# A change to a kernel

A Trainium2 kernel in raw Bass. Each change is traced through the code before it is run; then its result is given, and at the end why.

## The inputs

From the reference program:

~~~python
kernel_name = 'mk_lm_tower_d2_tok_ids256_r4_7c9a2e'
~~~

The reference program's inputs, by name, type and shape:

~~~text
x: int32 [64, 256]
L0_tok_emb_table: float32 [256, 64]
L0_tok_W1: float32 [64, 128]
L0_tok_b1: float32 [64]
L0_tok_W2: float32 [64, 64]
L0_tok_b2: float32 [64]
L0_tok_gamma: float32 [64]
L0_tok_beta: float32 [64]
L0_attn_x_mix: float32 [6, 64]
L0_attn_W_r: float32 [64, 64]
L0_attn_W_k: float32 [64, 64]
L0_attn_W_v: float32 [64, 64]
L0_attn_W_o: float32 [64, 64]
L0_attn_A_w: float32 [64, 64]
L0_attn_B_w: float32 [64, 64]
L0_attn_b_w: float32 [64]
L0_attn_A_a: float32 [64, 64]
L0_attn_B_a: float32 [64, 64]
L0_attn_b_a: float32 [64]
L0_attn_A_g: float32 [64, 128]
L0_attn_B_g: float32 [128, 64]
L0_attn_k_k: float32 [64]
L0_attn_k_a: float32 [64]
L0_attn_r_k: float32 [64]
L0_attn_gn_w: float32 [64]
L0_attn_gn_b: float32 [64]
L0_ffn_gamma: float32 [64]
L0_ffn_beta: float32 [64]
L0_ffn_Wr: float32 [64, 8]
L0_ffn_br: float32 [8]
L0_ffn_W1: float32 [8, 64, 128]
L0_ffn_b1: float32 [8, 128]
L0_ffn_W2: float32 [8, 128, 64]
L0_ffn_b2: float32 [8, 64]
L1_attn_qkv_w: float32 [64, 192]
L1_attn_qkv_b: float32 [192]
L1_attn_proj_w: float32 [64, 64]
L1_attn_proj_b: float32 [64]
L1_ffn_W_gat: float32 [64, 16]
L1_ffn_att_src: float32 [4, 4]
L1_ffn_att_dst: float32 [4, 4]
L1_ffn_b_gat: float32 [16]
L1_ffn_ln_gamma: float32 [16]
L1_ffn_ln_beta: float32 [16]
L1_ffn_W1: float32 [4, 64, 128]
L1_ffn_b1: float32 [4, 128]
L1_ffn_W2: float32 [4, 128, 64]
L1_ffn_b2: float32 [4, 64]
L1_ffn_edge_index: int32 [2, 262144]
~~~

## The kernel

This version passes the check below. Parts that the changes do not touch are left out, as marked.

~~~python
from contextlib import ExitStack
import numpy as np
import concourse.bass as bass
from concourse import mybir
ALU=mybir.AluOpType; ACT=mybir.ActivationFunctionType; AX=mybir.AxisListType
F32=mybir.dt.float32; I32=mybir.dt.int32; U32=mybir.dt.uint32; BF16=mybir.dt.bfloat16
P=128; D=64; M=16384; NT=M//P; EPS=1e-5
HALVES=[(0,slice(0,D)),(1,slice(D,P))]
GI=16
AI=32
T=256; C=64; NC=T//C; LANES=2; ITERS=64//2//LANES
DECAY=-0.6065306597126334
PE_STEPS="xg h0 proj glin vtok zz ss BKt At gtk bon G1 G2 L p2 x2 p4 x4 p8 x8 EE MKV E2 Z0 Z1 W W1T Sp0 O0 U1 Sp1 O1 U2 Sp2 O2 U3 O3 yT wo".split()
ACT_STEPS="h0s xs V th za sgt tw ta sq e1 e2 e3 lnk rn BKs Ats gts bons p2s p4s p8s EEs MKVs E2s Z0s W1Ts S1 S2 S3 Os osq lnv rstd yTs".split()
DVE_STEPS="oneh sg w cs cm a kq ssm kn A R b0 B t1 kp K rk g1 g2 l o d1 d2 d4 d8 Z1 W U1 U2 U3 mu oc var on gw gb bv ob og h".split()
COLS="b_w b_a k_k k_a r_k mr mw mk mv ma mg b_w2 b_a2 nk_a".split()
A_STEPS=dict(pe="xT qkv sc PT pv oT pj".split(), act="xs xTs q ex PTs oTs".split(), dve="kb vb mx sb sm rc on h".split())
G_STEPS=dict(pe="xT hg".split(), act="xs xTs hgs".split(), dve="ms rs md rd".split())
Y_STEPS=dict(pe=["h0","h1","y0","h2","y1","h3","y2","y3"], act=[f"g{e}" for e in range(4)], dve=["b0","b1"])
NE=262144; EC=NE//P
RC=EC
CW=64; NCH=RC//CW; NB=3; FPC=2
OOB=float(1<<20)
BIG=1e30
ROW=24
KBIAS=0x20000000
LOC=11; XL=7
class Lane:
    def __init__(self,banks,pe,act,dve,first):
        self.ps=banks; self.pe=pe; self.act=act; self.dve=dve; self.first=first
def merge_at(j,half):
    start=sum(14+i for i in range(1,j))
    return (start+1+(half*(1+j)))%2
def network():
    steps=[("x",1<<b,1<<lv if lv<LOC else 0) for lv in range(1,LOC+1) for b in range(lv-1,-1,-1)]
    for j in range(1,XL+1):
        steps+=[("sign",j,0),("move",2*j-1,0)]+[("x",16<<b,0) for b in range(j-1,-1,-1)]
        steps+=[("move",2*j,0)]+[("x",1<<b,0) for b in range(LOC-1,-1,-1)]
    return steps
def prog(nc, x, embT_d, w1T_d, tb1_d, w2T_d, rows_d, proj_d, wv_d, ag_d, lora_d, bg_d, wo_d, cols_d,
         gam_d, wr_d, br_d, w1_d, b1_d, w2_d, b2_d, qkv_d, proj1_d, wg_d, att_d, lw1_d, lb1_d, lw2_d, lb2_d, fin_d, edges, out):
    with ExitStack() as ctx:
        sb=lambda n,s,d=F32: ctx.enter_context(nc.sbuf_tensor(n,s,d))
        pt=lambda n,s,d=F32: ctx.enter_context(nc.psum_tensor(n,s,d))
        sem=lambda n: ctx.enter_context(nc.semaphore(n))
        dram=lambda n,s,d=F32: nc.dram_tensor(n,s,d,kind="Internal").ap()
        xTd=dram("xT_d",(32*D,512)); tbl=dram("node_table",(M,ROW)); yd=dram("expert_out",(M,4*D))
        keys_d=dram("sorted_keys",(NE,)); sort_d=dram("sort_exchange",(NE,)); piv_d=dram("row_pivots",(P,RC//64)); first_d=dram("row_firsts",(P,))
        ep_d=dram("end_positions",(M+1,)); ad_e=dram("edge_dst_terms",(NE,4)); gates_d=dram("gate_rows",(4,8,8,512)); sums_d=dram("sums_sorted",(NE,ROW))
        H=sb("h_res",[P,NT,D]); ident=sb("ident",[P,P]); ones_f=sb("ones_f",[P,P])
        A0=0; C0=12164; D0=31620; TOTAL=42300; S0=TOTAL-2*RC
        arena=sb("arena",[P,TOTAL])
        def bump(off,end):
            at=[off]
            def take(shape,dt=F32):
                n=int(np.prod(shape)); n=n if dt!=BF16 else (n+1)//2
                v=arena[:,at[0]:at[0]+n]; at[0]+=n
                assert at[0]<=end,(at[0],end)
                if dt!=F32: v=v.bitcast(dt)
                if len(shape)==2: v=v.rearrange("p (a b) -> p a b",b=shape[1])
                if len(shape)==3: v=v.rearrange("p (a b c) -> p a b c",b=shape[1],c=shape[2])
                return v
            take.at=at
            return take
        PS=[pt(f"bank{k}",[P,512]) for k in range(8)]
        zero_b=sb("zero_b",[P,P],BF16); rowp_f=sb("rowp_f",[P,1]); rowp_i=sb("rowp_i",[P,1],I32); rowbase=sb("rowbase",[P,1])
        sgn_i=sb("sign_bits",[P,8],I32); sgn=sb("signs",[P,8]); sgm=sb("sign_changes",[P,8])
        thr=sb("node_thresholds",[P,NT],I32); frow=sb("row_firsts_all",[P,P]); piv=sb("pivots",[P,RC//64]); prevk=sb("previous_row_last",[P,1])
        r1=sb("search_a",[P,NT]); r2=sb("search_b",[P,NT]); r3=sb("search_c",[P,NT]); idx1=sb("pivot_row_idx",[P,NT],I32); idx2=sb("key_block_idx",[P,NT],I32)
        endp=sb("end_pos",[P,NT]); startp=sb("start_pos",[P,NT]); none_=sb("no_edges",[P,NT]); sidx=sb("start_idx",[P,NT],I32); eidx=sb("end_idx",[P,NT],I32)
        zrow=sb("zero_word",[1,1]); rowk=sb("row_flags",[P,8]); rowi=sb("row_ints",[P,8],I32); fidx=sb("first_end_idx",[P,1],I32); didx=sb("first_dst_idx",[P,1],I32)
        sorting=bump(S0,TOTAL); K=[sorting([RC]),sorting([RC])]
        late=bump(A0,C0); gidx=late([RC],I32); cont=late([RC]); neg=late([RC]); nodeG=late([NT,ROW]); esf=late([NT,4])
        rowx=late([3,20]); crow=late([2,20]); fixr=late([ROW]); fixw=late([2,4]); dst0=late([ROW]); cT=late([5,P]); cM=late([P+1]); cS=late([P+1]); zfill=bump(11400,C0)([512])
        land2=bump(D0,TOTAL)([NT,32]); land3=bump(A0,C0)([NT,64]); same=bump(3*RC,C0)([RC])
        strm=bump(C0,D0); adx=strm([RC,4]); rch=strm([NB*CW,ROW]).rearrange("p (s c) f -> p s c f",s=NB)
        ee=strm([CW,4]); mm_=strm([CW+1,4]); xe=strm([2*CW,4]).rearrange("p (k c) f -> p k c f",k=2); carry=strm([2,ROW])
        s_ld=sem("edges_loaded"); s_const=sem("constants_ready"); s_v=sem("dve_step"); s_key=sem("keys_ready")
        s_sd=sem("sort_block_ready"); s_st=sem("sort_block_stored"); s_sl=sem("sort_block_loaded")
        s_ks=sem("keys_stored"); s_fr=sem("row_firsts_loaded"); s_i2=sem("search_indices_ready"); s_l2=sem("pivots_gathered"); s_l3=sem("blocks_gathered")
        s_eps=sem("end_positions_ready"); s_ep=sem("end_positions_stored"); s_epl=sem("start_positions_loaded"); s_zf=sem("zeros_for_terms_ready"); s_zs=sem("terms_zeroed")
        s_gi=sem("gather_indices_ready"); s_ads=sem("dst_terms_scattered"); s_adl=sem("dst_terms_loaded"); s_d0=sem("first_dst_gathered")
        s_gat=[sem(f"gathered_{k}") for k in range(NB)]; s_sum=sem("sums_ready"); s_sst=[sem(f"sums_stored_{k}") for k in range(NB)]
        s_xa=sem("exp_arguments_ready"); s_xd=sem("exp_done"); s_ct=sem("carry_ready"); s_cp=sem("carry_transposed"); s_ca=sem("carry_exp_arguments"); s_ce=sem("carry_exp_done")
        s_fg=sem("first_ends_gathered"); s_fw2=sem("first_ends_ready"); s_fs=sem("first_ends_scattered"); s_eg=[sem(f"ends_gathered_{g}") for g in range(NT//32)]
        s_na=sem("node_exp_arguments"); s_ne=sem("node_exp_done")
        front=bump(A0,S0)
        raw=front([4,P]); wx=front([4,P]); ws=front([4,P])
        vraw=front([D]); vx=front([D]); vs=front([D])
        graw=front([2,P]); gx=front([2,P]); gsf=front([2,P])
        lora=front([2,P]); bg=front([D]); wo=front([2,D])
        cols=front([len(COLS)]); rows=front([5,D])
        onesblk=front([P])
        tab=front([2,2*D]); tm=front([2,D]); tst=front([4])
        embT=front([256])[0:D]; w1T=front([D])[0:D]; w2T=front([D])[0:D]; tb1=front([1])[0:D]; hT=front([256])[0:D]
        mg1=front([2,D]); mg2=front([2,D]); ml=front([2,D]); i64=front([D])
        blk=front([D])[0:D]; mrep=front([6,D])[0:D]
        flag=front([T]); ip_i=front([2],I32); ip=front([2])
        jb_i=front([D],I32)[0:D]; pb_i=front([1],I32)[0:D]; pb_f=front([1])[0:D]; lnb=front([2])
        s_tv=sem("table_variance")
        early=bump(front.at[0],S0); dst_i=early([EC],I32); src_i=early([EC],I32)
        L=[]
        for l in range(LANES):
            B=Lane(PS[4*l:4*l+4],sem(f"pe_step_{l}"),sem(f"act_step_{l}"),sem(f"dve_step_{l}"),1); L.append(B)
            B.ld=sem(f"tokens_loaded_{l}"); B.tk=front([512],I32)
            B.oneh=front([2,512]); B.x=front([257]); B.h0=front([4,D]); B.th=front([T]); B.za=front([T])
            B.sg=front([2,T]); B.w=front([T]); B.a=front([T]); B.cs=front([T]); B.e1=front([T])
            B.e2=front([T]); B.e3=front([T]); B.kq=front([T]); B.kp=front([T])
            B.rk=front([T]); B.b0=front([T]); B.AR=front([4,2,D]); B.B=front([T]); B.K=front([T]); B.V=front([4,D])
            B.gt=front([4,D]); B.bon=front([4]); B.BK=front([2,4,D]); B.YA=front([4,2,D]); B.g1=front([4,2,D])
            B.g2=front([4,2,D]); B.lo=front([2,4,D]); B.pp=front([2,4,D]); B.p4=front([2,4,D]); B.p8=front([4,D])
            B.dta=front([4,D]); B.dtb=front([4,D]); B.EE=front([2,4,D]); B.E2=front([4,D]); B.Z0=front([4,2,D])
            B.Z1=front([4,2,D]); B.Wy=front([4,2,D]); B.W1T=front([4,D]); B.U=front([4,D]); B.S=front([4,D])
            B.O=front([4,D]); B.oc=front([4,D]); B.osq=front([4,D]); B.st=front([4,4]); B.yT=front([T])
            B.sq=B.osq.rearrange("p c d -> p (c d)"); B.rn=B.yT; B.cm=B.O.rearrange("p c d -> p (c d)")
        s_w=sem("weights_loaded"); s_c=sem("masks_ready"); s_cb=sem("masks_copied"); s_prep=sem("weights_ready");
        s_t=sem("table_matmul"); s_ta=sem("table_act"); s_tt=sem("table_ready"); s_out=sem("out_stored"); s_z=sem("zeros_ready"); s_g=sem("pool_chain")
        col=lambda n: cols[:,COLS.index(n):COLS.index(n)+1]
        STEPS=dict(pe=PE_STEPS,act=ACT_STEPS,dve=DVE_STEPS)
        def mk(eng,me):
            def wait(l,i,*names):
                for e,st,sm in (("pe",PE_STEPS,L[l].pe),("act",ACT_STEPS,L[l].act),("dve",DVE_STEPS,L[l].dve)):
                    at=[st.index(nm.split(":")[1]) for nm in names if nm.split(":")[0]==e]
                    if at: eng.wait_ge(sm,i*len(st)+max(at)+(2 if e=="dve" else 1))
                if me=="pe": nc.tensor.ldweights(zero_b[:,:],tile_position=(0,0))
            return wait
        def c4(t): return t.rearrange("p (c t) -> p c t",c=4)
        halves=HALVES
        s_mc=sem("layer_masks_ready")
        con=bump(D0+4400,S0)
        fgam=con([2]); fwr=con([8]); fbr=con([8]); fw1=con([8,P]); fb1=con([8]); fw2=con([8,D]); fb2=con([D]); i2=con([D])
        con2=bump(D0+5130,S0)
        aw=con2([3*D]); ap=con2([D]); hmask=con2([8]); vmask=con2([2])
        gw=con2([16]); gatt=con2([2,16]); lw1=con2([4,P]); lb1=con2([4]); lw2=con2([4,D]); lb2=con2([4,D])
        iot=sb("iota8",[P,8]); iot_i=sb("iota8_i",[P,8],I32); mk_i=sb("mask_iota",[P,2],I32); mkf=sb("mask_iota_f",[P,2])
        eps=sb("eps",[P,1])
        xn=bump(C0,D0)([NT,D])
        sq=bump(C0+8192,D0)([NT,D])
        lst=sb("ln_stat",[P,4,NT])
        s_la=sem("norm_to_act"); s_lb=sem("norm_from_act"); s_lc=sem("norm_log")
        def lanes(pref,n,banks,first=0):
            return [Lane(PS[l*banks:(l+1)*banks],sem(f"{pref}_pe_{l}"),sem(f"{pref}_act_{l}"),sem(f"{pref}_dve_{l}"),first) for l in range(n)]
        big=bump(A0,C0); xTa=big([NT//2,P])
        GB=bump(C0+8192,D0)([2,3,512])
        take=bump(C0+8192,D0)
        GC=NT//2; lgs=take([GC,8]); t8=take([GC,8]); q0=take([GC,8]); q1=take([GC,8]); lg2=take([GC,8])
        m1=take([GC]); m2=take([GC]); i1=take([GC]); dd0=take([GC]); w12=take([2,GC]); iom=take([8]); pm_i=take([1],I32); pm=take([1])
        wfa=take([NT+4,8]); gT=take([8,512])
        FL=[]
        for l in range(2):
            B=Lane(PS[4*l:4*l+4],None,None,None,0); FL.append(B)
            B.hT=big([3,512]); B.hS=take([2,512]); B.oT=take([512])
            B.h,B.y,B.bk=(sem(f"ffn0_{n}_{l}") for n in ("hidden","summed","turned_back")); B.g=[sem(f"ffn0_gates_loaded_{l}_{q}") for q in range(3)]
            B.ge,B.ev,B.mu,B.ha=(sem(f"ffn0_{n}_{l}") for n in ("gelu","sum_copied","gated","added"))
        s_xn=sem("ffn0_norm_half"); s_xt=sem("ffn0_turned"); s_xs=sem("ffn0_turned_copied"); s_lg=sem("ffn0_logits"); s_gd=sem("ffn0_gate_difference"); s_gt=sem("ffn0_gate_tanh")
        s_gw=sem("ffn0_gates"); s_wt=sem("ffn0_gates_turned"); s_ws=sem("ffn0_gates_copied"); s_fc=sem("ffn0_constants"); s_gs=sem("gate_rows_stored"); NK=NT//8
        AL=lanes("attn1",4,2,first=1); take=bump(C0+8192,D0)
        for B in AL:
            B.xs=take([D]); B.xT=take([P]); B.Q=take([P]); B.K=take([8,D]); B.V=take([2,D]); B.E=take([8,D])
            B.PT=take([4,P]); B.mx=take([8]); B.rs=take([8]); B.o=take([D]); B.oT=take([P])
        GL=lanes("gat",2,4,first=1); take=bump(C0+8192,D0)
        for B in GL:
            B.xs=take([4,D]); B.xT=take([512]); B.tm=take([4,16])
        YL=lanes("ffn1",2,4,first=1); take=bump(D0,D0+5130)
        for B in YL:
            B.xT=take([512]); B.hT=take([2,512]); B.ys=take([2,512])
        s_xst=[sem("xT_stored_0"),sem("xT_stored_1")]; s_tst=[sem("table_stored_0"),sem("table_stored_1")]
        s_xld=[sem("xT_loaded_0"),sem("xT_loaded_1")]; s_yst=[[sem(f"y{q}_stored_{l}") for l in range(2)] for q in range(2)]
        s_fw=sem("layer0_weights_loaded"); s_w2=sem("layer1_weights_loaded"); s_one=sem("ones_rows_ready")
# ... lines 170 to 187 left out
        ends=bump(C0+8192+NB*CW*ROW+2048,D0)([NT,ROW])
        fy=bump(S0,TOTAL); yb=[fy([8,4*D]),fy([8,4*D])]
        s_th=sem("gate_difference_ready"); s_tw=sem("gate_tanh_ready"); s_yl=[sem("y_loaded_0"),sem("y_loaded_1")]; s_yu=sem("y_used"); s_fn=sem("tokens_ready"); s_fv=sem("final_variance"); s_fl=sem("final_log"); s_fr2=sem("final_rstd")
        s_fin=sem("final_rows_loaded"); s_ya=sem("y_added")
# ... lines 192 to 197 left out
        def _(sp):
# ... lines 199 to 248 left out
            with sp.Fori(0,GI) as i:
                for l in range(2):
                    need(sp,GL[l],G_STEPS,i,"act:xTs")
                    sp.dma_start(x4[:,bass.ds(i*2+l,1),:],GL[l].xT[0:D].unsqueeze(1)).then_inc(s_xst[l],16)
                    need(sp,GL[l],G_STEPS,i,"dve:rd")
                    sp.dma_start(t4[:,bass.ds((i*2+l)*4,4),:],nodeG[:,bass.ds((i*2+l)*4,4),:]).then_inc(s_tst[l],16)
# ... lines 255 to 257 left out
                for l in range(2):
                    if i: need(sp,YL[l],Y_STEPS,i-1,"pe:h3")
                    sp.dma_start(YL[l].xT[0:D].unsqueeze(1),x4[:,i*2+l:i*2+l+1,:]).then_inc(s_xld[l],16)
            def y_store(i):
                for q in range(2):
                    for l in range(2):
                        need(sp,YL[l],Y_STEPS,i,f"dve:b{q}")
                        sp.dma_start(y4[:,(i*2+l)*4:(i*2+l)*4+4,q,:],four(YL[l].ys[:,q,:])).then_inc(s_yst[q][l],16)
            y_load(0)
            sp.wait_ge(s_ads,16*NT)
            sp.dma_start(adx,ad_e.rearrange("(p c) f -> p c f",p=P)).then_inc(s_adl,16)
            for j in range(NCH):
                for i in range(FPC*j,min(FPC*j+FPC,GI)):
                    if i+1<GI: y_load(i+1)
                    y_store(i)
                sp.wait_ge(s_sum,j+1)
                sp.dma_start(sums3[:,j*CW:(j+1)*CW,:],rch[:,j%NB,:,:]).then_inc(s_sst[j%NB],16)
            for q in range(2):
                for l in range(2): sp.wait_ge(s_yst[q][l],16*GI)
            yv=yd.rearrange("(n p) f -> p n f",p=P)
            def y_in(i,first):
                for b in range(2):
                    if not first: sp.wait_ge(s_yu,2*i+b-1)
                    sp.dma_start(yb[b],yv[:,bass.ds((i*2+b)*8,8),:]).then_inc(s_yl[b],16)
            y_in(0,True)
            with sp.Fori(1,NT//16) as i:
                y_in(i,False)
            sp.wait_ge(s_fn,1)
            sp.dma_start(out.rearrange("(n p) f -> p n f",p=P), H[:,:,:]).then_inc(s_out,16)
            sp.wait_ge(s_out,16)
        @block.gpsimd
        def _(pool):
            G=nc.gpsimd; n=[0]
            def lk(ins):
                n[0]+=1; ins.then_inc(s_g,1); pool.wait_ge(s_g,n[0])
            lk(G.iota(rowp_i[:,:], pattern=[[0,1]], base=0, channel_multiplier=1))
            lk(G.iota(sgn_i[:,:], pattern=[[0,8]], base=0, channel_multiplier=1))
            lk(G.iota(thr[:,:], pattern=[[P,NT]], base=1, channel_multiplier=1))
            lk(G.memset(zrow[:,:],0.0)); lk(G.memset(prevk[:,:],0.0))
            G.memset(zero_b[:,:],0.0).then_inc(s_const,1)
            pool.wait_ge(s_const,1)
            lk(G.iota(iot_i[:,:],pattern=[[1,8]],base=0,channel_multiplier=0))
            lk(G.iota(mk_i[:,:],pattern=[[0,2]],base=0,channel_multiplier=1))
            G.memset(ones_f[:,:],1.0).then_inc(s_mc,1)
            pool.wait_ge(s_mc,1)
            lk(G.memset(raw[:,:,:],0.0))
            lk(G.memset(graw[:,:,:],0.0)); lk(G.memset(wo[:,:,:],0.0)); G.memset(lora[:,:,:],0.0).then_inc(s_z,1)
            pool.wait_ge(s_z,1)
            lk(G.iota(ip_i[:,:],pattern=[[P,2]],base=0,channel_multiplier=1))
            lk(G.memset(onesblk[:,:],0.0));
            lk(G.memset(flag[:,:],1.0))
            lk(G.memset(onesblk[0:D,0:D],1.0)); lk(G.memset(onesblk[D:P,D:P],1.0))
            lk(G.memset(flag.rearrange("p (c t) -> p c t",c=NC)[:,:,0:1],0.0))
            aff=lambda o,pat,mult,base,op: G.affine_select(out=o,in_=ones_f[0:o.shape[0],0:64] if len(o.shape)==2 and o.shape[1]==64 else ones_f[:,:],compare_op=op,fill=0.0,base=base,pattern=pat,channel_multiplier=mult)
            lk(aff(ident[:,:],[[1,P]],-1,0,ALU.is_equal))
            lk(aff(mrep[:,0,:],[[1,D]],-1,0,ALU.is_gt))
            lk(aff(mrep[:,1,:],[[1,D]],-1,0,ALU.is_ge))
            lk(aff(mrep[:,2,:],[[-1,D]],1,0,ALU.is_gt))
            lk(G.iota(jb_i[:,:],pattern=[[1,4],[0,16]],base=0,channel_multiplier=0))
            G.iota(pb_i[:,:],pattern=[[0,1]],base=0,channel_multiplier=1).then_inc(s_c,1)
            pool.wait_ge(s_c,1)
            for l in range(LANES): pool.wait_ge(L[l].ld,16*(ITERS+1))
            for l in range(LANES): pool.wait_ge(L[l].dve,ITERS*len(DVE_STEPS)+1); pool.wait_ge(L[l].pe,ITERS*len(PE_STEPS)); pool.wait_ge(L[l].act,ITERS*len(ACT_STEPS))
            G.memset(zfill,0.0).then_inc(s_zf,1)
            pool.wait_ge(s_i2,1)
            for t in range(NT):
                G.indirect_dma_start(out=land2[:,t,:],out_offset=None,in_=piv_d,in_offset=bass.IndirectOffsetOnAxis(ap=idx1[:,t:t+1],axis=0)).then_inc(s_l2,16)
            pool.wait_ge(s_i2,2)
            for t in range(NT):
                G.indirect_dma_start(out=land3[:,t,:],out_offset=None,in_=keysb,in_offset=bass.IndirectOffsetOnAxis(ap=idx2[:,t:t+1],axis=0)).then_inc(s_l3,16)
            pool.wait_ge(s_gi,1); pool.wait_ge(s_zs,16)
            for i in range(GI):
                for l in range(2):
                    need(pool,GL[l],G_STEPS,i,"dve:rd")
                    for t in range((i*2+l)*4,(i*2+l)*4+4):
                        G.indirect_dma_start(out=ad_e,out_offset=bass.IndirectOffsetOnAxis(ap=sidx[:,t:t+1],axis=0),
                            in_=nodeG[:,t,20:24],in_offset=None,bounds_check=NE-1,oob_is_err=False).then_inc(s_ads,16)
            ended(pool,GL,G_STEPS,GI)
            for l in range(2): pool.wait_ge(s_tst[l],16*GI)
            G.indirect_dma_start(out=dst0,out_offset=None,in_=tbl,in_offset=bass.IndirectOffsetOnAxis(ap=didx[:,0:1],axis=0)).then_inc(s_d0,16)
# ... lines 338 to 343 stand in the diff
            G.indirect_dma_start(out=fixr,out_offset=None,in_=sums_d,in_offset=bass.IndirectOffsetOnAxis(ap=fidx[:,0:1],axis=0)).then_inc(s_fg,16)
            pool.wait_ge(s_fw2,1)
            G.indirect_dma_start(out=sums_d,out_offset=bass.IndirectOffsetOnAxis(ap=fidx[:,0:1],axis=0),in_=fixr,in_offset=None).then_inc(s_fs,16)
            pool.wait_ge(s_fs,16)
            for t in range(NT):
                G.indirect_dma_start(out=ends[:,t,:],out_offset=None,in_=sums_d,in_offset=bass.IndirectOffsetOnAxis(ap=eidx[:,t:t+1],axis=0)).then_inc(s_eg[t//GT],16)
        @block.tensor
        def _(pe):
            mm=lambda o,a,b,st=True,sp_=True: nc.tensor.matmul(o,a,b,start=st,stop=sp_,skip_group_check=True)
            ps0=L[0].ps
            pe.wait_ge(s_w,16*16)
            mm(ps0[0][0:D,0:256],w1T[:,:],embT[:,:]).then_inc(s_t,1)
            pe.wait_ge(s_ta,1)
            for v in range(2):
                r=mm(ps0[1][:,v*D:(v+1)*D],hT[:,v*P:(v+1)*P],w2T[:,:])
            r.then_inc(s_t,1)
            pe.wait_ge(s_tt,1)
            pe.wait_ge(s_c,1)
            wait=mk(pe,"pe")
            def it(i):
                def step(fn):
                    for l in range(LANES):
                        B=L[l]
                        r=fn(l,B,lambda *n: wait(l,i,*n))
                        r.then_inc(B.pe,1)
                def xg(l,B,w):
                    w("dve:oneh")
                    for h,s in halves:
                        for v in range(2):
                            r=mm(B.ps[0][s,0:T],tab[:,v,0:D],B.oneh[:,v,h*T:(h+1)*T],v==0,v==1)
                    return r
                step(xg)
                def h0(l,B,w):
                    for t in range(4):
                        for v in range(2):
                            r=mm(B.ps[1][:,t*D:(t+1)*D],B.oneh[:,v,t*P:(t+1)*P],tab[:,v,D:2*D],v==0,v==1)
                    return r
                step(h0)
                def proj(l,B,w):
                    w("act:xs")
                    for q in range(4):
                        o=B.ps[q//2][:,(q%2)*T:(q%2+1)*T]
                        mm(o,wx[:,q,:],B.x[:,1:257],True,False); r=mm(o,ws[:,q,:],B.x[:,0:256],False,True)
                    return r
                step(proj)
                def glin(l,B,w):
                    for h,s in halves:
                        o=B.ps[2][:,h*T:(h+1)*T]
                        mm(o,gx[:,h,:],B.x[:,1:257],True,False); r=mm(o,gsf[:,h,:],B.x[:,0:256],False,True)
                    return r
                step(glin)
                def vtok(l,B,w):
                    for c in range(4):
                        for h,s in halves:
                            o=B.ps[3][s,c*D:(c+1)*D]
                            mm(o,B.x[s,1+c*D:1+c*D+D],vx[s,:],True,False); r=mm(o,B.x[s,c*D:c*D+D],vs[s,:],False,True)
                    return r
                step(vtok)
                def zz(l,B,w):
                    w("act:th","act:za")
                    mm(B.ps[1][:,0:T],lora[:,0,:],B.th[:,:]); return mm(B.ps[1][:,T:2*T],lora[:,1,:],B.za[:,:])
                step(zz)
                def ss(l,B,w):
                    w("act:sq","act:sgt")
                    return mm(B.ps[2][:,0:T],onesblk[:,:],B.sq[:,:])
                step(ss)
                def each(o,a,b,l,B):
                    for c in range(4):
                        for h,s in halves:
                            r=mm(o(c)[s],a(c)[s],b(c)[s])
                    return r
                def BKt(l,B,w):
                    w("act:tw","act:ta","dve:B","dve:K")
                    each(lambda c:B.ps[1][:,c*D:(c+1)*D],lambda c:B.B[:,c*D:(c+1)*D],lambda c:idh,l,B)
                    return each(lambda c:B.ps[1][:,T+c*D:T+(c+1)*D],lambda c:B.K[:,c*D:(c+1)*D],lambda c:idh,l,B)
                step(BKt)
                def At(l,B,w):
                    w("act:V","dve:A")
                    return each(lambda c:B.ps[3][:,c*D:(c+1)*D],lambda c:B.AR[:,c,0,:],lambda c:idh,l,B)
                step(At)
                def gtk(l,B,w):
                    w("dve:sg","dve:ssm")
# ... lines 426 to 663 left out
        def _(act):
# ... lines 665 to 676 left out
            def it(i):
# ... lines 678 to 682 left out
                for l in range(LANES):
                    wait(l,i,"dve:oneh")
                    act.dma_start(L[l].tk[:,:],xr[bass.ds((i+1)*LANES+l,1),:].broadcast_to((P,512))).then_inc(L[l].ld,16)
# ... lines 686 to 756 left out
            with act.Fori(0,AI) as i:
# ... lines 758 to 761 left out
                def xs(B,l):
                    return A.copy(B.xs.unsqueeze(1),xn[:,bass.ds(i*4+l,1),:])
# ... lines 764 to 773 left out
            def gat(i,first):
# ... lines 775 to 778 left out
                step(lambda B,l:A.copy(B.xs,xn[:,bass.ds((i*2+l)*4,4),:]))
# ... lines 780 to 783 left out
                def hgs(B,l):
                    return A.copy(nodeG[:,bass.ds((i*2+l)*4,4),0:16],B.ps[1][:,0:D].rearrange("p (t f) -> p t f",t=4))
# ... lines 786 to 813 left out
        def _(dve):
# ... lines 815 to 930 left out
            def it(i):
# ... lines 932 to 982 left out
                step(lambda B,l:V.tensor_tensor(H[:,bass.ds((i*LANES+l)*4,4),:].rearrange("p (h t) d -> p h t d",t=2),B.ps[0][:,T:2*T].rearrange("p (t h d) -> p h t d",t=2,h=2),B.h0[:,:,:].rearrange("p (h t) d -> p h t d",t=2),ALU.add),"pe:wo","act:h0s")
# ... lines 984 to 1059 left out
            def prepare(i):
# ... lines 1061 to 1076 left out
                if i==26:
                    V.tensor_scalar(gidx,ki,16383,None,ALU.bitwise_and)
                    V.tensor_scalar(rowi[:,0:1],prevk[:,:].bitcast(I32),14,None,ALU.logical_shift_right)
                    V.tensor_scalar(didx[:,:],kd[:,0:1],16383,None,ALU.bitwise_and)
                    V.memset(cont[:,0:1],0.0)
                    lk(V.tensor_copy(rowk[:,0:1],kd[:,0:1]))
                if i==27:
                    V.tensor_copy(rowk[:,2:3],rowi[:,0:1])
                    lk(V.tensor_tensor(cont[:,1:RC],kd[:,1:RC],kd[:,0:RC-1],ALU.is_equal))
                if i==28: lk(V.tensor_scalar(neg,cont,-1.0,BIG,ALU.add,ALU.mult))
                if i==29: lk(V.tensor_scalar(same,kd,rowk[:,0:1],None,ALU.is_equal))
                if i==30: lk(V.tensor_reduce(rowk[:,1:2],same,AX.X,ALU.add))
                if i==31:
                    dve.wait_ge(s_epl,16)
                    V.tensor_tensor(none_[:,:],startp[:,:],endp[:,:],ALU.is_equal)
                    V.tensor_tensor(rowk[:,3:4],rowk[:,2:3],rowk[:,0:1],ALU.is_equal)
                    V.tensor_scalar(rowk[:,4:5],rowk[:,1:2],float(RC)-0.5,None,ALU.is_gt)
                    lk(V.tensor_scalar(rowk[:,5:6],rowp_f[:,:],float(RC),-1.0,ALU.mult,ALU.add))
                    V.tensor_scalar(r2[:,:],none_[:,:],OOB,None,ALU.mult)
                    V.tensor_tensor(rowk[:,4:5],rowk[:,4:5],rowk[:,3:4],ALU.mult)
                    lk(V.tensor_tensor(rowk[:,5:6],rowk[:,5:6],rowk[:,1:2],ALU.add))
                    V.tensor_tensor(r2[:,:],r2[:,:],startp[:,:],ALU.add)
                    V.tensor_scalar(rowk[:,6:7],rowk[:,4:5],-1.0,BIG,ALU.add,ALU.mult)
                    V.tensor_scalar(rowk[:,7:8],rowk[:,3:4],-1.0,BIG,ALU.add,ALU.mult)
                    lk(V.tensor_scalar(none_[:,:],none_[:,:],-BIG,None,ALU.mult))
                    V.tensor_copy(fidx[:,:],rowk[:,5:6])
                    V.tensor_copy(sidx[:,:],r2[:,:]).then_inc(s_gi,1)
                    dve.wait_ge(s_gi,1)
            for i in range(AI):
                prepare(i)
                def step(fn,*names):
                    for l,B in enumerate(AL):
                        need(dve,B,A_STEPS,i,*names)
                        fn(B,l).then_inc(B.dve,1)
                step(lambda B,l:V.tensor_tensor(B.K,B.ps[0][:,P+D:2*P].unsqueeze(1).broadcast_to((P,8,D)),h8(hmask),ALU.mult),"act:q")
                def vb(B,l):
                    v=lambda t: t.rearrange("p (g e d) -> p g e d",g=8,e=2)
                    return V.tensor_tensor(v(B.V.rearrange("p w f -> p (w f)")),v(B.ps[0][:,2*P:3*P]),vmask.unsqueeze(1).unsqueeze(3).broadcast_to((P,8,2,8)),ALU.mult)
                step(vb,"pe:qkv")
                step(lambda B,l:V.tensor_reduce(B.mx,sc(B),AX.X,ALU.max),"pe:sc")
                step(lambda B,l:V.tensor_tensor(B.E,sc(B),h8(B.mx),ALU.subtract),"dve:mx")
                step(lambda B,l:V.tensor_reduce(B.rs,B.E,AX.X,ALU.add),"act:ex")
                step(lambda B,l:V.reciprocal(B.rs,B.rs),"dve:sm")
                step(lambda B,l:V.tensor_tensor(B.o.rearrange("p (h d) -> p h d",h=8),B.ps[0][:,384:448].rearrange("p (h d) -> p h d",h=8),B.rs.unsqueeze(2).broadcast_to((P,8,8)),ALU.mult),"pe:pv","dve:rc")
                def hh(B,l):
                    v=H[:,bass.ds(i*4+l,1),:]
                    return V.tensor_tensor(v,v,B.ps[0][:,448:512].unsqueeze(1),ALU.add)
                step(hh,"pe:pj")
            ended(dve,AL,A_STEPS,AI)
            norm(H[:,:,:],xn)
            for B in GL: V.memset(B.tm,0.0).then_inc(B.dve,1)
            with dve.Fori(0,GI) as i:
                def step(fn,*names):
                    for l,B in enumerate(GL):
                        need(dve,B,G_STEPS,i,*names)
                        if not names[1:]: dve.wait_ge(B.dve,i*len(G_STEPS["dve"])+1)
                        fn(B,l).then_inc(B.dve,1)
                for k,(m,r_) in enumerate((("hgs","ms"),("hgs","md"))):
                    step(lambda B,l:V.tensor_tensor(B.tm,nodeG[:,bass.ds((i*2+l)*4,4),0:16],b4(gatt[:,k,:]),ALU.mult),"act:hgs",*(["dve:rs"] if k else []))
                    step(lambda B,l:V.tensor_reduce(nodeG[:,bass.ds((i*2+l)*4,4),16+4*k:20+4*k],B.tm.rearrange("p t (g e) -> p t g e",g=4),AX.X,ALU.add),f"dve:{r_}")
            ended(dve,GL,G_STEPS,GI)
            lk(V.tensor_tensor(esf,nodeG[:,:,16:20],nodeG[:,:,20:24],ALU.add))
            lk(V.scalar_tensor_tensor(out=esf,in0=esf,scalar=0.2,in1=esf,op0=ALU.mult,op1=ALU.max))
            V.memset(carry[:,1,0:20],0.0)
            lk(V.memset(carry[:,1,20:24],-BIG))
            for B in YL: V.memset(B.ys[:,0,0:1],0.0).then_inc(B.dve,1)
            def bias1(i):
                for q in range(2):
                    for l,B in enumerate(YL):
                        if i: dve.wait_ge(s_yst[q][l],16*i)
                        need(dve,B,Y_STEPS,i,f"pe:y{2*q+1}")
                        v=lambda t: t.rearrange("p (t f) -> p t f",t=4)
                        V.tensor_tensor(v(B.ys[:,q,:]),v(B.ps[2+q][:,:]),b4(lb2[:,2*q:2*q+2,:].rearrange("p a b -> p (a b)")),ALU.add).then_inc(B.dve,1)
            head=lambda f: f//4 if f<16 else f-16
            for j in range(NCH):
                for i in range(FPC*j,min(FPC*j+FPC,GI)): bias1(i)
                c0=j*CW; cs=slice(c0,c0+CW); b=j%2; R=rch[:,j%NB,:,:]
                if j==0:
                    dve.wait_ge(s_adl,16); dve.wait_ge(s_d0,16)
                    lk(V.tensor_copy(adx[:,0,:],dst0[:,20:24]))
                for f in range(4):
                    last=V.tensor_tensor_scan(adx[:,cs,f],cont[:,cs],adx[:,cs,f],0.0 if j==0 else adx[:,c0-1,f:f+1],ALU.mult,ALU.add)
                lk(last)
                dve.wait_ge(s_gat[j%NB],16*CW*(j//NB+1))
                V.tensor_copy(mm_[:,0,:],carry[:,1-b,20:24])
                lk(V.tensor_tensor(ee,R[:,:,16:20],adx[:,cs,:],ALU.add))
                lk(V.scalar_tensor_tensor(out=ee,in0=ee,scalar=0.2,in1=ee,op0=ALU.mult,op1=ALU.max))
                for f in range(4):
                    last=V.tensor_tensor_scan(mm_[:,1:CW+1,f],neg[:,cs],ee[:,:,f],carry[:,1-b,20+f:21+f],ALU.add,ALU.max)
                lk(last)
                V.tensor_tensor(xe[:,1],ee,mm_[:,1:CW+1,:],ALU.subtract)
                lk(V.tensor_tensor(xe[:,0],mm_[:,0:CW,:],neg[:,cs].unsqueeze(2).broadcast_to((P,CW,4)),ALU.add))
                V.tensor_tensor(xe[:,0],xe[:,0],mm_[:,1:CW+1,:],ALU.subtract).then_inc(s_xa,1)
                dve.wait_ge(s_xd,j+1)
                h4=R[:,:,0:16].rearrange("p c (g e) -> p c g e",g=4)
                V.tensor_copy(R[:,:,16:20],xe[:,1])
                V.tensor_copy(R[:,:,20:24],mm_[:,1:CW+1,:])
                lk(V.tensor_tensor(h4,h4,xe[:,1].unsqueeze(3).broadcast_to((P,CW,4,4)),ALU.mult))
                for f in range(20):
                    last=V.tensor_tensor_scan(R[:,:,f],xe[:,0,:,head(f)],R[:,:,f],carry[:,1-b,f:f+1],ALU.mult,ALU.add)
                lk(last)
                V.tensor_copy(carry[:,b,:],R[:,CW-1,:]).then_inc(s_sum,1)
                dve.wait_ge(s_sum,j+1)
            cr=carry[:,(NCH-1)%2,:]
            V.tensor_copy(rowx[:,0,:],cr[:,0:20])
            V.tensor_copy(rowx[:,1,0:16].rearrange("p (g e) -> p g e",e=4),cr[:,20:24].unsqueeze(2).broadcast_to((P,4,4)))
            V.tensor_copy(rowx[:,1,16:20],cr[:,20:24])
            V.tensor_copy(rowx[:,2,:],rowk[:,6:7].broadcast_to((P,20))).then_inc(s_ct,1)
            V.memset(cM[0:20,0:1],-BIG)
            lk(V.memset(cS[0:20,0:1],0.0))
            dve.wait_ge(s_cp,1)
            lk(V.tensor_copy(cT[0:20,0:3,:],PS[0][0:20,0:3*P].rearrange("p (k r) -> p k r",k=3)))
            lk(V.tensor_tensor_scan(cM[0:20,1:P+1],cT[0:20,2,:],cT[0:20,1,:],-BIG,ALU.add,ALU.max))
            V.tensor_tensor(cT[0:20,4,:],cT[0:20,1,:],cM[0:20,1:P+1],ALU.subtract)
            lk(V.tensor_tensor(cT[0:20,3,:],cM[0:20,0:P],cT[0:20,2,:],ALU.add))
            V.tensor_tensor(cT[0:20,3,:],cT[0:20,3,:],cM[0:20,1:P+1],ALU.subtract).then_inc(s_ca,1)
            dve.wait_ge(s_ce,1)
            lk(V.tensor_tensor(cT[0:20,4,:],cT[0:20,4,:],cT[0:20,0,:],ALU.mult))
            V.tensor_tensor_scan(cS[0:20,1:P+1],cT[0:20,3,:],cT[0:20,4,:],0.0,ALU.mult,ALU.add).then_inc(s_ct,1)
            dve.wait_ge(s_cp,2); dve.wait_ge(s_fg,16)
            V.tensor_copy(crow[:,0,:],PS[1][:,0:20])
            lk(V.tensor_scalar(crow[:,1,:],PS[1][:,32:52],rowk[:,7:8],None,ALU.add))
            lk(V.tensor_tensor(fixw[:,1,:],fixr[:,20:24],crow[:,1,16:20],ALU.max))
            lk(V.tensor_tensor(fixw[:,0,:],fixr[:,20:24],fixw[:,1,:],ALU.subtract))
            lk(V.tensor_copy(fixr[:,20:24],fixw[:,1,:]))
            V.tensor_tensor(fixw[:,1,:],crow[:,1,16:20],fixw[:,1,:],ALU.subtract).then_inc(s_ca,1)
            dve.wait_ge(s_ce,2)
            f4=lambda t: t.rearrange("p (g e) -> p g e",e=4); w4=lambda k: fixw[:,k,:].unsqueeze(2).broadcast_to((P,4,4))
            for k,t in ((0,fixr),(1,crow[:,0,:])):
                V.tensor_tensor(f4(t[:,0:16]),f4(t[:,0:16]),w4(k),ALU.mult)
                last=V.tensor_tensor(t[:,16:20],t[:,16:20],fixw[:,k,:],ALU.mult)
            lk(last)
            V.tensor_tensor(fixr[:,0:20],fixr[:,0:20],crow[:,0,:],ALU.add).then_inc(s_fw2,1)
            dve.wait_ge(s_fin,16)
            for g in range(NG):
                F=FS[g%2]; ts=slice(g*GT,(g+1)*GT)
                E=ends[:,ts,:]; G4=nodeG[:,ts,:]
                g4=lambda t: t.rearrange("p n (g e) -> p n g e",g=4); x4_=lambda t: t.unsqueeze(3).broadcast_to((P,GT,4,4))
                r16=lambda k: fin[:,k,:].unsqueeze(1).broadcast_to((P,GT,16)); c16=lambda k: F.st[:,k,:].unsqueeze(2).broadcast_to((P,GT,16))
                e4=lambda t: t.unsqueeze(2).broadcast_to((P,GT,4))
                V.memset(F.sc8[:,:,4:8],-BIG)
                dve.wait_ge(s_eg[g],16*GT)
                lk(V.tensor_tensor(E[:,:,20:24],E[:,:,20:24],e4(none_[:,ts]),ALU.add))
                lk(V.tensor_tensor(F.den,E[:,:,20:24],esf[:,ts,:],ALU.max))
                V.tensor_tensor(F.nx[:,0],E[:,:,20:24],F.den,ALU.subtract)
                V.tensor_tensor(F.nx[:,1],esf[:,ts,:],F.den,ALU.subtract).then_inc(s_na,1)
                dve.wait_ge(s_na,g+1)
                dve.wait_ge(s_ne,g+1)
                V.tensor_tensor(F.den,E[:,:,16:20],F.nx[:,0],ALU.mult)
                V.tensor_tensor(g4(F.agg),g4(E[:,:,0:16]),x4_(F.nx[:,0]),ALU.mult)
                lk(V.tensor_tensor(g4(F.asq),g4(G4[:,:,0:16]),x4_(F.nx[:,1]),ALU.mult))
                V.tensor_tensor(F.agg,F.agg,F.asq,ALU.add)
                lk(V.scalar_tensor_tensor(out=F.den,in0=F.den,scalar=1e-16,in1=F.nx[:,1],op0=ALU.add,op1=ALU.add))
                lk(V.reciprocal(F.den,F.den))
                lk(V.tensor_tensor(g4(F.agg),g4(F.agg),x4_(F.den),ALU.mult))
                lk(V.tensor_tensor(F.agg,F.agg,r16(0),ALU.add))
                lk(V.tensor_reduce(F.st[:,0,:],F.agg,AX.X,ALU.add))
                lk(V.scalar_tensor_tensor(out=F.agg,in0=c16(0),scalar=-1.0/16,in1=F.agg,op0=ALU.mult,op1=ALU.add))
                lk(V.tensor_tensor(F.asq,F.agg,F.agg,ALU.mult))
                V.tensor_reduce(F.st[:,1,:],F.asq,AX.X,ALU.add).then_inc(s_fv,1)
                dve.wait_ge(s_fr2,g+1)
                lk(V.tensor_tensor(F.agg,F.agg,c16(3),ALU.mult))
                lk(V.tensor_tensor(F.agg,F.agg,r16(1),ALU.mult))
                lk(V.tensor_tensor(F.agg,F.agg,r16(2),ALU.add))
                lk(V.tensor_reduce(F.sc8[:,:,0:4],F.agg.rearrange("p n (g e) -> p n e g",g=4),AX.X,ALU.add))
                lk(V.tensor_scalar(F.sc8[:,:,0:4],F.sc8[:,:,0:4],0.25,None,ALU.mult))
                for t in range(GT): last=V.max(F.m8[:,t,:],F.sc8[:,t,:])
# ... lines 1244 to 1299 left out
~~~

## The check

Each version is built for the chip and then run in the instruction-level simulator with its race detector on. The run must end, and the outputs must be finite and agree with the reference within bounds. A version can fail by a data race, a semaphore race, a deadlock, NaN or inf, wrong values, a read of memory that it has not written, or a refusal by the build. The simulator fills memory that was never written with NaN and refuses most reads of bytes that still belong to an earlier tile.

## Change 1, to the kernel above

~~~diff
--- before.py
+++ after.py
@@ -338,6 +338,8 @@
             for j in range(NCH):
                 if j>=NB: pool.wait_ge(s_sst[j%NB],16*(j//NB))
                 for c in range(CW):
+                    if c%4==0 and c>=8: pool.wait_ge(s_gat[j%NB],16*(CW*(j//NB)+c-8))
+                    if c%4==0 and c<8 and j: pool.wait_ge(s_gat[(j-1)%NB],16*(CW*((j-1)//NB)+CW-8+c))
                     G.indirect_dma_start(out=rch[:,j%NB,c,:],out_offset=None,in_=tbl,
                         in_offset=bass.IndirectOffsetOnAxis(ap=gidx[:,j*CW+c:j*CW+c+1],axis=0)).then_inc(s_gat[j%NB],16)
             for k in range(NB): pool.wait_ge(s_sst[k],16*len(range(k,NCH,NB)))
~~~

### Trace

1. The diff has one hunk, in the Pool gather loop. Before every fourth gather it adds one of two waits: for `c>=8` on `s_gat[j%NB]` at `16*(CW*(j//NB)+c-8)`, and for `c<8` with `j` nonzero on `s_gat[(j-1)%NB]` at `16*(CW*((j-1)//NB)+CW-8+c)`. No buffer, shape, index or increment changes.

2. Sizes: `EC=NE//P` is 262144/128 = 2048, so `RC`=2048, `CW`=64, `NCH`=32, `NB`=3. Chunk j issues 64 indirect gathers, each `.then_inc(s_gat[j%NB],16)`. Each chunk therefore adds 1024 to its own semaphore.

3. Can an added wait ask for more than has been issued? At j=0, c=8 the target is 0, met at once. At c=12 it is 64, with 12 gathers issued (192 possible). At c=60 it is 832, with 60 issued (960). At j=1, c=0 the wait is on `s_gat[0]` at 16*56 = 896, and at c=4 it is 960; all 1024 are coming. At j=3, c=8 the target is 16*64 = 1024 on `s_gat[0]`, left by chunk 0; at c=12 it is 1088, with 76 gathers issued in total (1216). At j=31, c=60: `31%3`=1, `31//3`=10, target 16*(640+52) = 11072, with 700 issued (11200). Every target lies below what Pool has already issued, so no cycle forms here.

4. Does a new wait block something another engine needs first? Pool waits only on its own earlier gathers, whose indices and table were ready before the loop: `s_gi` and the `s_tst` waits stand above. The older wait `s_sst[j%NB]` at `16*(j//NB)` still guards reuse of the `rch` slot. Deadlock is closed.

5. Which increments can meet the wait at j=0, c=12? Twelve gathers are in flight on `s_gat[0]`: the c=8 wait was for 0 and held nothing back. The target is 64, the sum of four full gathers. The code means gathers 0 to 3, yet any of the twelve may supply the counts. The Trainium skill, "DMA: Bandwidth & Descriptors", says each DMA's 16 comes from engines that finish independently, and that when in-flight DMAs share one semaphore a wait on a lower multiple can pass before the earlier DMA has landed. It asks for one semaphore per in-flight slot. Pool's issue order does not choose among those completions, so different increments can meet this wait.

6. Does a prior wait narrow the set later? At c=16 the target is 128, with 16 gathers issued and only a count of 64 known to have arrived. The same ambiguity holds up to c=60, and again at 896 and 960 on the previous chunk's semaphore, where the total is 1024. Only the trivial cases escape: c=8 at j=0, and c=8 at j=3, where 1024 was completed through `s_sum`, then `s_sst`.

7. How do the older waits on the same semaphores look by comparison? DVE waits `16*CW*(j//NB+1)`, the full sum of all gathers issued so far on that slot. The next 64 on it come only after `s_sst`, which follows `s_sum`. That wait has a single possible set of increments. `s_eg` likewise has one semaphore per 32-tile group, and `s_yst` one per half and lane, with `bias1` waiting for each store before the next is possible. The new waits are the partial ones.

8. Does the ambiguity reach data? Pool reads nothing gathered after the added waits; `rch` is consumed by DVE behind the full count. So neither a memory race nor a wrong value follows from an early pass: the waits only throttle. The fault lies in the semaphore itself, whose threshold crossing is not tied to particular increments.

9. Legality: `pool.wait_ge` with a constant is the form already used in this loop, and no memory is added. No space or operand question arises.

10. Weighing: deadlock, data hazard and space are all closed. What remains is the partial-count wait, first at j=0, c=12 with target 64 and twelve gathers in flight, and it is there on every schedule by construction. The one doubt is whether the detector treats gathers of one Pool queue as completing in order; the skill gives no such order. The forecast is a semaphore race at the first nonzero added wait.

Verdict before the run: it fails with a semaphore race (chance of passing: 20 in 100).

### Result

The version failed with a semaphore race.

~~~text
SemaphoreRace: Pool (I-2350) waits for semaphore $121 gathered_0 >= 64, which can be met by Pool (I-2313) (incremented it to 16), Pool (I-2316) (incremented it to 32), Pool (I-2319) (incremented it to 48), Pool (I-2322) (incremented it to 64) and also by Pool (I-2338) (incremented it to 144), Pool (I-2341) (incremented it to 160), Pool (I-2344) (incremented it to 176), Pool (I-2347) (incremented it to 192): on hardware the wait may pass after either.
~~~

## Trying a fix

Step 5 found this fault. Pool's `gathered_0 >= 64` is its c=12 wait at j=0: four gathers count to 16 through 64, and the four at 144 through 192 can stand in for them. Both added lines need complete counts, which require no new semaphore.

~~~diff
--- before.py
+++ after.py
@@ -339,6 +339,6 @@
                 if j>=NB: pool.wait_ge(s_sst[j%NB],16*(j//NB))
                 for c in range(CW):
-                    if c%4==0 and c>=8: pool.wait_ge(s_gat[j%NB],16*(CW*(j//NB)+c-8))
-                    if c%4==0 and c<8 and j: pool.wait_ge(s_gat[(j-1)%NB],16*(CW*((j-1)//NB)+CW-8+c))
+                    if c%12==0 and c: pool.wait_ge(s_gat[j%NB],16*(CW*(j//NB)+c))
+                    if c==0 and j: pool.wait_ge(s_gat[(j-1)%NB],16*CW*((j-1)//NB+1))
                     G.indirect_dma_start(out=rch[:,j%NB,c,:],out_offset=None,in_=tbl,
                         in_offset=bass.IndirectOffsetOnAxis(ap=gidx[:,j*CW+c:j*CW+c+1],axis=0)).then_inc(s_gat[j%NB],16)
~~~

Each wait now equals every increment issued so far on its semaphore: 192 at j=0, c=12, and 1024 before chunk 1. Later increments are ordered after it, so none can substitute. At most twelve gathers stay in flight, but the window drains in batches. Targets never exceed issued counts, so no deadlock follows; DVE's full-count waits and the slot guards stay unchanged. A fault hidden further on is the remaining risk. Chance of passing: 93 in 100.

The patched version passed the check.

The run confirms that complete counts close the race; the patched version was not run on a chip. The patch cures the fault but adds more order than a throttle needs. Each wait now drains every gather in flight, where the change meant eight to stay in flight while the oldest four finished. That overlap is given up; the cap of twelve, which the partial counts did not ensure, now holds. Both hunk lines ran together, so neither is proven alone.

## Why change 1 failed

The rule comes from the message and from the page that step 5 cites: several DMAs in flight on one semaphore can fill a lower threshold together, and the wait does not tell which of them have landed. Before the change Pool had no such wait, and DVE asked for the whole of what had been issued on the slot.

On a chip an early pass only loosens the throttle. DVE still waits for the full 1024 per chunk and `s_sst` guards slot reuse; the passing kernel had no throttle. So the data is safe and only the checker objects (not run on a chip).

The trace in hindsight. Step 5 decided it, naming the very wait that the message reports.

Step 6 is false in "Only the trivial cases escape: c=8 at j=0, and c=8 at j=3". At c=8 the target is `16*CW*(j//NB)` for every j: 0 at j=0, 1 and 2, and for later j a total already complete through `s_sum` and `s_sst`. All 32 of those waits escape.

The result settles step 10's doubt: the detector does not take all gathers from one Pool queue as completing in order. The patched version passed with the gathers still on their one semaphore per slot and only the wait points and targets changed.

To carry over. When a throttle wait is added on a semaphore shared by several DMAs in flight, check at each trip every increment that its target leaves out. Each must be ordered after the wait, as when the target is the sum of everything issued so far and the rest is issued only after the wait. Or it must be ordered after the increments that the target counts, as when an earlier wait proved that total before the later DMAs were issued. An increment ordered after neither can meet the wait in their place.
